# A change to a kernel

A Trainium2 kernel in raw Bass. Each change is traced through the code before it is run; then its result is given, and at the end why.

## The inputs

From the reference program:

~~~python
kernel_name = 'mk_perceiver_d1_seqx_r4_43f408'
~~~

The reference program's inputs, by name, type and shape:

~~~text
x: float32 [8, 64, 256]
ctx_1024: float32 [8, 1601, 256]
L0_xattn_Wq: float32 [256, 256]
L0_xattn_bq: float32 [256]
L0_xattn_Wk: float32 [256, 256]
L0_xattn_bk: float32 [256]
L0_xattn_Wv: float32 [256, 256]
L0_xattn_bv: float32 [256]
L0_xattn_Wo: float32 [256, 256]
L0_xattn_bo: float32 [256]
L0_attn_norm1_w: float32 [256]
L0_attn_norm2_w: float32 [256]
L0_attn_g_wq: float32 [256, 256]
L0_attn_g_kv_down: float32 [256, 64]
L0_attn_g_k_up: float32 [64, 64]
L0_attn_g_v_up: float32 [64, 64]
L0_attn_g_wo: float32 [256, 256]
L0_attn_l_wq: float32 [256, 256]
L0_attn_l_wk: float32 [256, 64]
L0_attn_l_wv: float32 [256, 64]
L0_attn_l_wo: float32 [256, 256]
L0_ffn_router_w: float32 [8, 256]
L0_ffn_router_b: float32 [8]
L0_ffn_expert_w: float32 [8, 256, 256]
L0_ffn_expert_b: float32 [8, 256]
~~~

## The kernel

This version passes the check below. Parts that the changes do not touch are left out, as marked.

~~~python
from contextlib import ExitStack
import concourse.bass as bass
import numpy as np
from concourse import mybir
F32 = mybir.dt.float32
F32R = mybir.dt.float32r
ALU = mybir.AluOpType
ACT = mybir.ActivationFunctionType
AX = mybir.AxisListType
P = 128
B, NQ, D = 8, 64, 256
T = 1601
H, DH = 16, 16
DC = D // P
HC = H // DC
PAIRS = HC // 2
TP = T + 1
NT = -(-T // P)
TLAST = T - (NT - 1) * P
NCH = 4
CH = 402
VW = DH + 1
COLS = HC * NQ
TT = B * NQ // P
LN_EPS = 1e-5
RMS_EPS = 1e-6
KV, LAT = 4, 64
E = 8
POS = 2 * NT
AHEAD = [[] for _ in range(POS)]
for _n in range(NCH):
    AHEAD[_n].append(("K", 0, _n))
AHEAD[4].append(("OUT",))
for _n, _k in enumerate((6, 7, 9, 10)):
    AHEAD[_k].append(("K", 1, _n))
for _i in range(2 * PAIRS * NCH):
    AHEAD[4 + _i // 2].append(("MAX", _i))
for _j, _k in enumerate((12, 14, 16, 18, 20, 22, 24)):
    AHEAD[_k].append(("V", _j))
for _c in range(DC):
    AHEAD[21 + _c].append(("SHIFT", _c))
ORDER = [item for at in AHEAD for item in at]
NV = -(-NT // 2)
NM = 2 * PAIRS * NCH
SPLIT_AT = (13, 16, 19, 22)
BANKS = 3
START_BANKS = BANKS + DC
OUT_ITEM = ("OUT",)
def known(b, value):
    return isinstance(b, int) and b == value
def bank_numbers(b):
    if known(b, 0):
        return {item: i % START_BANKS for i, item in enumerate(i for i in ORDER if i != OUT_ITEM)}
    return {item: i % BANKS for i, item in enumerate(ORDER)}
def bank_before(b, item):
    mine = bank_numbers(b)
    seen = list(mine)[:list(mine).index(item)]
    same = [i for i in seen if mine[i] == mine[item] and not (i == OUT_ITEM and known(b, 1))]
    if same:
        return same[-1], b
    if known(b, 0):
        return None, None
    old = bank_numbers(b - 1)
    return [i for i in old if old[i] == mine[item]][-1], b - 1
def max_piece(i):
    return i // (PAIRS * NCH), i // NCH % PAIRS, i % NCH
def cols(n, real=False):
    return slice(n * CH, min((n + 1) * CH, T if real else TP))
def rows(t):
    return TLAST if t == NT - 1 else P
def cross_attention(nc, x1, ident, head_mask, x, ctx_t, wq, bq, wk, bk, wv, bv, wo, bo):
    with ExitStack() as ctx:
        def sb(name, shape, dt=F32):
            return ctx.enter_context(nc.sbuf_tensor(name, shape, dt))
        def ps(name, shape):
            return ctx.enter_context(nc.psum_tensor(name, shape, F32))
        def sem(name):
            return ctx.enter_context(nc.semaphore(name))
        raw = sb("raw", [P, NCH, DC, CH])
        ctx_hi = [sb(f"ctx_hi{i}", [P, DC, TP], F32R) for i in range(2)]
        ctx_lo = [sb(f"ctx_lo{i}", [P, DC, TP], F32R) for i in range(2)]
        k_hi = [sb(f"k_hi{i}", [P, DC, TP], F32R) for i in range(2)]
        k_lo = [sb(f"k_lo{i}", [P, DC, TP], F32R) for i in range(2)]
        v = [sb(f"v{i}", [P, NT, H, VW]) for i in range(2)]
        probs = [sb(f"probs{i}", [P, DC, COLS]) for i in range(2)]
        q_hi = sb("q_hi", [P, DC, B * NQ], F32R)
        q_lo = sb("q_lo", [P, DC, B * NQ], F32R)
        qb_hi = [sb(f"qb_hi{i}", [P, DC, HC, NQ], F32R) for i in range(2)]
        qb_lo = [sb(f"qb_lo{i}", [P, DC, HC, NQ], F32R) for i in range(2)]
        w_hi = sb("w_hi", [P, DC, 2 * D], F32R)
        w_lo = sb("w_lo", [P, DC, 2 * D], F32R)
        wo_pad = sb("wo_pad", [P, 4, D])
        shift = [sb(f"shift{i}", [P, DC, COLS]) for i in range(2)]
        bq_col = sb("bq_col", [P, DC])
        bk_col = sb("bk_col", [P, DC])
        bv_row = sb("bv_row", [P, D])
        bo_row = sb("bo_row", [P, D])
        maxima = sb("maxima", [P, 2 * PAIRS, NCH])
        neg_max = sb("neg_max", [P, 2 * PAIRS])
        o_sb = sb("o_sb", [P, 4 * NQ])
        o_sum = sb("o_sum", [P, 4 * NQ])
        o_rec = sb("o_rec", [P, 4 * NQ])
        o_n = sb("o_n", [P, 4, NQ])
        gate = sb("gate", [P, 1])
        stats = sb("stats", [P, TT, 6])
        mv = sb("mv", [P, TT, 2])
        rstd = sb("rstd", [P, TT])
        spare = v[1][:].rearrange("p t h w -> p (t h w)")
        x_in, xn = (spare[:, i * TT * D:(i + 1) * TT * D].rearrange("p (k d) -> p k d", k=TT) for i in range(2))
        xn_t = spare[:, 2 * TT * D:3 * TT * D].rearrange("p (c q) -> p c q", c=DC)
        q_f = xn_t
        w_raw = probs[0][:]
        wq_sb = probs[1][:, 0, :].rearrange("p (c n) -> p c n", c=DC)
        scores = [ps(f"scores{i}", [P, DC, COLS]) for i in range(2)]
        work = [ps(f"work{i}", [P, 512]) for i in range(BANKS)]
        o_ps = ps("o_ps", [P, 4 * NQ])
        raw_in = [sem(f"raw_in{n}") for n in range(NCH)]
        x_loaded = sem("x_loaded")
        w_loaded = sem("w_loaded")
        b_loaded = sem("b_loaded")
        wo_loaded = sem("wo_loaded")
        consts = sem("consts")
        wo_zeroed = sem("wo_zeroed")
        v_filled = sem("v_filled")
        pads = sem("pads")
        hi_done = sem("hi_done")
        lo_done = sem("lo_done")
        dve_step = sem("dve_step")
        std_done = sem("std_done")
        var_done = sem("var_done")
        xn_done = sem("xn_done")
        xt_full = sem("xt_full")
        xt_done = sem("xt_done")
        q_full = sem("q_full")
        q_split = sem("q_split")
        w_split = sem("w_split")
        qb_ready = sem("qb_ready")
        k_full = sem("k_full")
        khi_done = sem("khi_done")
        klo_done = sem("klo_done")
        v_full = sem("v_full")
        v_done = sem("v_done")
        m_full = sem("m_full")
        m_free = sem("m_free")
        negmax_ready = sem("negmax_ready")
        shift_full = sem("shift_full")
        shift_ready = sem("shift_ready")
        s_full = sem("s_full")
        shifted = sem("shifted")
        exp_done = sem("exp_done")
        pv_done = sem("pv_done")
        o_copied = sem("o_copied")
        o_step = sem("o_step")
        o_ready = sem("o_ready")
        out_full = sem("out_full")
        out_added = sem("out_added")
        x_tok = x.rearrange("b q d -> (b q) d").rearrange("(k p) d -> p k d", p=P)
        def bank(b, item):
            return (work + [scores[0][:, c, :] for c in range(DC)])[bank_numbers(b)[item]]
        out_bank = work[bank_numbers(1)[OUT_ITEM]]
        block = ctx.enter_context(nc.Block())
        @block.sync
        def _(sp):
            sp.dma_start(x_in, x_tok).then_inc(x_loaded, 16)
            def load(b, n):
                c = cols(n, real=True)
                src = ctx_t[bass.ds(b, 1), :, c].rearrange("b (c p) t -> p (b c) t", p=P)
                sp.dma_start(raw[:, n, :, 0:c.stop - c.start], src).then_inc(raw_in[n], 16)
            sp.dma_start(w_raw[:, 0, :].rearrange("p (c n) -> p c n", c=DC),
                         wk.rearrange("(c p) n -> p c n", p=P)).then_inc(w_loaded, 16)
            load(0, 0)
            sp.dma_start(w_raw[:, 1, :].rearrange("p (c n) -> p c n", c=DC),
                         wv.rearrange("(c p) n -> p c n", p=P)).then_inc(w_loaded, 16)
            for n in range(1, NCH):
                load(0, n)
            with sp.Fori(1, B) as b:
                for n in range(NCH):
                    sp.wait_ge(lo_done, NCH * (b - 1) + n + 1)
                    load(b, n)
        @block.gpsimd
        def _(pool):
            pool.memset(ident[:], 0.0).then_inc(consts, 1)
            pool.memset(head_mask[:], 1.0).then_inc(consts, 1)
            pool.wait_ge(consts, 2)
            pool.affine_select(out=ident[:], in_=ident[:], compare_op=ALU.not_equal, fill=1.0, base=0,
                               pattern=[[-1, P]], channel_multiplier=1).then_inc(consts, 1)
            pool.affine_select(out=head_mask[:], in_=head_mask[:], compare_op=ALU.is_ge, fill=0.0, base=0,
                               pattern=[[-DH, HC]], channel_multiplier=1).then_inc(consts, 1)
            pool.wait_ge(consts, 4)
            pool.affine_select(out=head_mask[:], in_=head_mask[:], compare_op=ALU.is_ge, fill=0.0, base=DH - 1,
                               pattern=[[DH, HC]], channel_multiplier=-1).then_inc(consts, 1)
            pool.memset(wo_pad[:], 0.0).then_inc(wo_zeroed, 1)
            for i in range(2):
                pool.memset(ctx_hi[i][:, :, T:TP].bitcast(F32), 0.0).then_inc(pads, 1)
                pool.memset(ctx_lo[i][:, :, T:TP].bitcast(F32), 0.0).then_inc(pads, 1)
            pool.memset(v[0][:, :, :, DH:VW], 1.0).then_inc(v_filled, 1)
            def split_lo(b, par, n):
                c = cols(n, real=True)
                pool.wait_ge(hi_done, NCH * b + n + 1)
                pool.tensor_tensor(ctx_lo[par][:, :, c], raw[:, n, :, 0:c.stop - c.start],
                                   ctx_hi[par][:, :, c].bitcast(F32), ALU.subtract).then_inc(lo_done, 1)
            def spread_q(b, par):
                if not (known(b, 0) or known(b, 1)):
                    pool.wait_ge(s_full, NT * (b - 1))
                for c in range(DC):
                    for k, (src, dst) in enumerate(((q_hi, qb_hi[par]), (q_lo, qb_lo[par]))):
                        q = src[:, c, bass.ds(b * NQ, NQ)].bitcast(F32).unsqueeze(1).to_broadcast([P, HC, NQ])
                        m = head_mask[:].unsqueeze(2).to_broadcast([P, HC, NQ])
                        ins = pool.tensor_tensor(dst[:, c], q, m, ALU.mult)
                ins.then_inc(qb_ready, 1)
            for n in range(NCH):
                split_lo(0, 0, n)
            pool.wait_ge(q_split, 2 * DC)
            pool.wait_ge(consts, 5)
            spread_q(0, 0)
            pool.wait_ge(xn_done, 1)
            pool.memset(v[1][:, :, :, DH:VW], 1.0).then_inc(v_filled, 1)
            for n in range(NCH):
                split_lo(1, 1, n)
            def period(b, par, last=False, split=True):
                if not last:
                    spread_q(b + 1, 1 - par)
                if split:
                    for n in range(NCH):
                        split_lo(b + 2, par, n)
            period(0, 0)
            with pool.Fori(0, 2) as i:
                period(2 * i + 1, 1)
                period(2 * i + 2, 0)
            period(5, 1)
            period(6, 0, split=False)
        @block.tensor
        def _(pe):
            pe.wait_ge(consts, 3)
            pe.wait_ge(xn_done, 1)
            for c in range(DC):
                for k in range(TT):
                    ins = pe.transpose(scores[0][:, c, k * P:(k + 1) * P], xn[:, k, c * P:(c + 1) * P], ident[:])
            ins.then_inc(xt_full, 1)
            pe.wait_ge(xt_done, DC)
            pe.wait_ge(b_loaded, 16 * 5)
            for c in range(DC):
                for e in range(DC):
                    ins = pe.matmul(scores[1][:, c, :], wq_sb[:, e, c * P:(c + 1) * P], xn_t[:, e, :],
                                    start=(e == 0), stop=(e == DC - 1))
                ins.then_inc(q_full, 1)
            def bank_free(b, item):
                prev, nb = bank_before(b, item)
                if prev is None:
                    return
                if prev[0] == "K":
                    pe.wait_ge(klo_done, 2 * NCH * nb + prev[1] * NCH + prev[2] + 1)
                elif prev[0] == "V":
                    pe.wait_ge(v_done, NV * nb + prev[1] + 1)
                elif prev[0] == "SHIFT":
                    pe.wait_ge(shift_ready, DC * nb + prev[1] + 1)
                elif prev[0] == "MAX":
                    pe.wait_ge(m_free, NM * nb + prev[1] + 1)
                elif prev[0] == "OUT":
                    pe.wait_ge(out_added, nb - 1)
            def project_k(b, par, c, n):
                pe.wait_ge(lo_done, NCH * b + n + 1)
                at = cols(n)
                terms = ((w_hi, ctx_hi), (w_lo, ctx_hi), (w_hi, ctx_lo))
                for j, (w, s) in enumerate(terms):
                    for e in range(DC):
                        ins = pe.matmul(bank(b, ("K", c, n))[:, 0:at.stop - at.start], w[:, e, c * P:(c + 1) * P], s[par][:, e, at],
                                        start=(j == 0 and e == 0), stop=(j == 2 and e == DC - 1))
                ins.then_inc(k_full, 1)
            def project_v(b, par, j):
                if j == 0:
                    pe.wait_ge(lo_done, NCH * (b + 1))
                terms = ((ctx_hi, w_hi), (ctx_hi, w_lo), (ctx_lo, w_hi))
                for t in range(2 * j, min(2 * j + 2, NT)):
                    r = rows(t)
                    o = bank(b, ("V", j))[0:r, (t % 2) * D:(t % 2 + 1) * D]
                    for e in range(DC):
                        for i, (s, w) in enumerate(terms):
                            ins = pe.matmul(o, s[par][:, e, t * P:t * P + r], w[:, e, D:2 * D],
                                            start=(e == 0 and i == 0), stop=(e == DC - 1 and i == 2))
                ins.then_inc(v_full, 1)
            def max_scores(b, par, i):
                c, p, n = max_piece(i)
                if i == 0:
                    pe.wait_ge(qb_ready, b + 1)
                if i % (PAIRS * NCH) < NCH:
                    pe.wait_ge(khi_done, 2 * NCH * b + NCH * c + n + 1)
                bank_free(b, ("MAX", i))
                at = cols(n)
                q = qb_hi[par][:, c].rearrange("p h q -> p (h q)")
                pe.matmul(bank(b, ("MAX", i))[:, 0:at.stop - at.start], q[:, p * P:(p + 1) * P], k_hi[par][:, c, at],
                          start=True, stop=True).then_inc(m_full, 1)
            def ahead(b, par, item):
                if item[0] == "K":
                    bank_free(b, item)
                    project_k(b, par, item[1], item[2])
                elif item[0] == "V":
                    bank_free(b, item)
                    project_v(b, par, item[1])
                elif item[0] == "MAX":
                    max_scores(b, par, item[1])
                elif item[0] == "SHIFT":
                    bank_free(b, item)
                    pe.wait_ge(negmax_ready, b + 1)
                    for p in range(PAIRS):
                        a = item[1] * PAIRS + p
                        ins = pe.transpose(bank(b, item)[:, p * P:(p + 1) * P],
                                           neg_max[:, a:a + 1].to_broadcast([P, P]), ident[:])
                    ins.then_inc(shift_full, 1)
            def project_out(b, par):
                pe.wait_ge(o_ready, b + 1)
                for j in range(4):
                    ins = pe.matmul(out_bank[NQ * par:NQ * par + NQ, 0:D], o_n[:, j, :], wo_pad[:, j, :],
                                    start=(j == 0), stop=(j == 3))
                ins.then_inc(out_full, 1)
            def score(b, par, t):
                slot = (par * NT + t) % 2
                r = rows(t)
                if t == 0:
                    if known(b, 0):
                        pe.wait_ge(v_done, NV)
                    pe.wait_ge(klo_done, 2 * NCH * (b + 1))
                if not (known(b, 0) and t < 2):
                    pe.wait_ge(shifted, NT * b + t - 1)
                at = slice(t * P, t * P + r)
                for c in range(DC):
                    o = scores[slot][0:r, c, :]
                    qh, ql = (q[par][:, c].rearrange("p h q -> p (h q)") for q in (qb_hi, qb_lo))
                    pe.matmul(o, k_hi[par][:, c, at], qh, start=True, stop=False)
                    pe.matmul(o, k_hi[par][:, c, at], ql, start=False, stop=False)
                    ins = pe.matmul(o, k_lo[par][:, c, at], qh, start=False, stop=True)
                ins.then_inc(s_full, 1)
            def weigh(b, par, t):
                slot = (par * NT + t) % 2
                r = rows(t)
                if t % 2 == 0:
                    pe.wait_ge(v_done, NV * b + t // 2 + 1)
                if t == 0 and not known(b, 0):
                    pe.wait_ge(o_copied, b)
                pe.wait_ge(exp_done, NT * b + t + 1)
                for h in range(H):
                    g, j = h % 4, h // 4
                    c, hh = h // HC, h % HC
                    ins = pe.matmul(o_ps[32 * g:32 * g + VW, j * NQ:(j + 1) * NQ], v[par][0:r, t, h, :],
                                    probs[slot][0:r, c, hh * NQ:(hh + 1) * NQ], start=(t == 0 and j == 0),
                                    stop=(t == NT - 1), skip_group_check=True)
                ins.then_inc(pv_done, 1)
            def period(b, par, first=False, last=False):
                for t in range(NT):
                    if t < NT - 1:
                        score(b, par, t + 1)
                    elif not last:
                        score(b + 1, 1 - par, 0)
                    for k in (2 * t, 2 * t + 1):
                        if k % 2:
                            weigh(b, par, t)
                        for item in AHEAD[k]:
                            if item[0] == "OUT":
                                if not first:
                                    if last:
                                        pe.wait_ge(v_done, NV * (b + 1))
                                    else:
                                        bank_free(b + 1, item)
                                    project_out(b - 1, 1 - par)
                            elif not last:
                                ahead(b + 1, 1 - par, item)
            pe.wait_ge(w_split, 2)
            pe.wait_ge(pads, 4)
            for item in ORDER:
                if item[0] != "OUT":
                    ahead(0, 0, item)
            score(0, 0, 0)
            period(0, 0, first=True)
            pe.wait_ge(wo_loaded, 16 * 4)
            with pe.Fori(0, 2) as i:
                period(2 * i + 1, 1)
                period(2 * i + 2, 0)
            period(5, 1)
            period(6, 0)
            period(7, 1, last=True)
            pe.wait_ge(out_added, B - 1)
            project_out(B - 1, 1)
        @block.scalar
        def _(act):
            act.dma_start(wq_sb, wq.rearrange("(c p) n -> p c n", p=P)).then_inc(b_loaded, 16)
            act.dma_start(bq_col[:], bq).then_inc(b_loaded, 16)
            act.dma_start(bk_col[:], bk).then_inc(b_loaded, 16)
            act.dma_start(bv_row[:], bv.partition_broadcast(P)).then_inc(b_loaded, 16)
            act.dma_start(bo_row[:], bo.partition_broadcast(P)).then_inc(b_loaded, 16)
            act.wait_ge(wo_zeroed, 1)
            for g in range(4):
                act.dma_start(wo_pad[32 * g:32 * g + DH, :, :],
                              wo.rearrange("(j g r) n -> g r j n", g=4, r=DH)[g]).then_inc(wo_loaded, 16)
            act.wait_ge(var_done, 1)
            act.activation(rstd[:], mv[:, :, 1], ACT.Sqrt).then_inc(std_done, 1)
            act.wait_ge(b_loaded, 16 * 5)
            def keep_k_hi(b, par, c, n):
                at = cols(n)
                act.wait_ge(k_full, 2 * NCH * b + NCH * c + n + 1)
                act.activation(k_hi[par][:, c, at], bank(b, ("K", c, n))[:, 0:at.stop - at.start], ACT.Identity,
                               bias=bk_col[:, c:c + 1]).then_inc(khi_done, 1)
            def exponent(b, par, t):
                slot = (par * NT + t) % 2
                r = rows(t)
                act.wait_ge(shifted, NT * b + t + 1)
                act.activation(probs[slot][0:r], probs[slot][0:r], ACT.Exp).then_inc(exp_done, 1)
            def split_hi(b, par, n):
                c = cols(n, real=True)
                act.wait_ge(raw_in[n], 16 * (b + 1))
                act.activation(ctx_hi[par][:, :, c], raw[:, n, :, 0:c.stop - c.start],
                               ACT.Copy).then_inc(hi_done, 1)
            def period(b, par, last=False, split=True):
                for t in range(NT):
                    if t < NT - 1:
                        exponent(b, par, t + 1)
                    elif not last:
                        exponent(b + 1, 1 - par, 0)
                    for k in (2 * t, 2 * t + 1):
                        for item in AHEAD[k]:
                            if item[0] == "K" and not last:
                                keep_k_hi(b + 1, 1 - par, item[1], item[2])
                        if split and k in SPLIT_AT:
                            split_hi(b + 2, par, SPLIT_AT.index(k))
            for item in ORDER:
                if item[0] == "K":
                    keep_k_hi(0, 0, item[1], item[2])
            act.wait_ge(w_split, 2)
            act.wait_ge(q_full, DC)
            exponent(0, 0, 0)
            period(0, 0)
            with act.Fori(0, 2) as i:
                period(2 * i + 1, 1)
                period(2 * i + 2, 0)
            period(5, 1)
            period(6, 0, split=False)
            period(7, 1, last=True, split=False)
        @block.vector
        def _(dve):
            dve.wait_ge(x_loaded, 16)
            for k in range(TT):
                ins = dve.bn_stats(stats[:, k, :], x_in[:, k, :])
            ins.then_inc(dve_step, 1)
            dve.wait_ge(dve_step, 1)
            for k in range(TT):
                ins = dve.bn_aggr(mv[:, k, :], stats[:, k, :])
            ins.then_inc(dve_step, 1)
            dve.wait_ge(dve_step, 2)
            dve.tensor_scalar(mv[:, :, 1], mv[:, :, 1], LN_EPS, None, ALU.add).then_inc(var_done, 1)
            dve.wait_ge(w_loaded, 32)
            kv = "p k (c n) -> p c k n"
            w_src = w_raw.rearrange(kv, c=DC)
            dve.tensor_copy(w_hi[:].rearrange("p c (k n) -> p c k n", k=2), w_src).then_inc(w_split, 1)
            dve.wait_ge(std_done, 1)
            dve.reciprocal(rstd[:], rstd[:]).then_inc(dve_step, 1)
            dve.wait_ge(dve_step, 3)
            for k in range(TT):
                ins = dve.tensor_scalar(xn[:, k, :], x_in[:, k, :], mv[:, k, 0:1], rstd[:, k:k + 1],
                                        ALU.subtract, ALU.mult)
            ins.then_inc(xn_done, 1)
            def split_hi(b, par, n):
                c = cols(n, real=True)
                dve.wait_ge(raw_in[n], 16 * (b + 1))
                dve.tensor_copy(ctx_hi[par][:, :, c], raw[:, n, :, 0:c.stop - c.start]).then_inc(hi_done, 1)
            dve.wait_ge(w_split, 1)
            dve.tensor_tensor(w_lo[:].rearrange("p c (k n) -> p c k n", k=2), w_src,
                              w_hi[:].bitcast(F32).rearrange("p c (k n) -> p c k n", k=2),
                              ALU.subtract).then_inc(w_split, 1)
            split_hi(0, 0, 0)
            dve.wait_ge(xt_full, 1)
            for c in range(DC):
                dve.tensor_copy(xn_t[:, c, :], scores[0][:, c, :]).then_inc(xt_done, 1)
            for n in range(1, NCH):
                split_hi(0, 0, n)
            dve.wait_ge(b_loaded, 16 * 5)
            dve.tensor_tensor(x1[:], x_in, bo_row[:].unsqueeze(1).to_broadcast([P, TT, D]),
                              ALU.add).then_inc(dve_step, 1)
            dve.wait_ge(q_full, DC)
            for c in range(DC):
                dve.tensor_scalar(q_f[:, c, :], scores[1][:, c, :], bq_col[:, c:c + 1], DH ** -0.5,
                                  ALU.add, ALU.mult).then_inc(dve_step, 1)
                dve.wait_ge(dve_step, 5 + c)
                dve.tensor_copy(q_hi[:, c, :], q_f[:, c, :]).then_inc(q_split, 1)
                dve.wait_ge(q_split, 2 * c + 1)
                dve.tensor_tensor(q_lo[:, c, :], q_f[:, c, :], q_hi[:, c, :].bitcast(F32),
                                  ALU.subtract).then_inc(q_split, 1)
            def keep_k_lo(b, par, c, n):
                at = cols(n)
                dve.wait_ge(khi_done, 2 * NCH * b + NCH * c + n + 1)
                src = bank(b, ("K", c, n))[:, 0:at.stop - at.start]
                dve.scalar_tensor_tensor(k_lo[par][:, c, at], src, bk_col[:, c:c + 1],
                                         k_hi[par][:, c, at].bitcast(F32), ALU.add,
                                         ALU.subtract).then_inc(klo_done, 1)
            def keep_v(b, par, j):
                dve.wait_ge(v_full, NV * b + j + 1)
                nt = min(2, NT - 2 * j)
                r = rows(2 * j)
                dve.tensor_tensor(
                    v[par][0:r, 2 * j:2 * j + nt, :, 0:DH],
                    bank(b, ("V", j))[0:r, 0:nt * D].rearrange("p (t h d) -> p t h d", t=nt, h=H),
                    bv_row[0:r].rearrange("p (h d) -> p h d", h=H).unsqueeze(1).to_broadcast([r, nt, H, DH]),
                    ALU.add).then_inc(v_done, 1)
            def keep_max(b, i):
                c, p, n = max_piece(i)
                at = cols(n, real=True)
                dve.wait_ge(m_full, NM * b + i + 1)
                dve.tensor_reduce(maxima[:, c * PAIRS + p, n:n + 1], bank(b, ("MAX", i))[:, 0:at.stop - at.start], AX.X,
                                  ALU.max).then_inc(m_free, 1)
                if i == NM - 1:
                    dve.wait_ge(m_free, NM * (b + 1))
                    dve.tensor_reduce(neg_max[:], maxima[:], AX.X, ALU.max,
                                      negate=True).then_inc(negmax_ready, 1)
            def keep_shift(b, par, c):
                dve.wait_ge(shift_full, DC * b + c + 1)
                dve.tensor_copy(shift[par][:, c, :], bank(b, ("SHIFT", c))[:, 0:COLS]).then_inc(shift_ready, 1)
            def subtract_max(b, par, t):
                slot = (par * NT + t) % 2
                r = rows(t)
                if t == 0:
                    dve.wait_ge(shift_ready, DC * (b + 1))
                dve.wait_ge(s_full, NT * b + t + 1)
                if not (known(b, 0) and t < 2):
                    dve.wait_ge(pv_done, NT * b + t - 1)
                dve.tensor_tensor(probs[slot][0:r], scores[slot][0:r], shift[par][0:r],
                                  ALU.add).then_inc(shifted, 1)
            def ahead(b, par, item):
                if item[0] == "K":
                    keep_k_lo(b, par, item[1], item[2])
                elif item[0] == "V":
                    keep_v(b, par, item[1])
                elif item[0] == "MAX":
                    keep_max(b, item[1])
                elif item[0] == "SHIFT":
                    keep_shift(b, par, item[1])
            def finish_sums(b):
                dve.wait_ge(pv_done, NT * (b + 1))
                dve.tensor_copy(o_sb[:], o_ps[:]).then_inc(o_copied, 1)
                dve.wait_ge(o_copied, b + 1)
                dve.memset(gate[:], 0.0)
                dve.stream_shuffle(o_sum[:], o_sb[:], [DH] * 32).then_inc(o_step, 1)
                dve.wait_ge(o_step, 2 * b + 1)
                dve.reciprocal(o_rec[:], o_sum[:]).then_inc(o_step, 1)
                dve.wait_ge(o_step, 2 * b + 2)
                dve.tensor_tensor(o_n[:].rearrange("p j q -> p (j q)"), o_sb[:], o_rec[:],
                                  ALU.mult).then_inc(o_ready, 1)
            def add_out(b, par, pair):
                dve.wait_ge(out_full, b + 1)
                at = slice(NQ * par, NQ * par + NQ)
                dst = x1[at, bass.ds(pair, 1), :].rearrange("p k d -> p (k d)")
                dve.tensor_tensor(dst, out_bank[at, 0:D], dst, ALU.add).then_inc(out_added, 1)
            def period(b, par, pair, first=False, last=False):
                if not first:
                    finish_sums(b - 1)
                for k in range(POS):
                    if k % 2 == 0 and k // 2 < NT - 1:
                        subtract_max(b, par, k // 2 + 1)
                    elif k % 2 == 0 and not last:
                        subtract_max(b + 1, 1 - par, 0)
                    for item in AHEAD[k]:
                        if item[0] == "OUT":
                            if not first:
# ... lines 561 to 579 left out
def rope_table(base):
    freq = np.float32(1.0) / np.float32(base) ** (np.arange(0, DH, 2, dtype=np.float32) / np.float32(DH))
    angle = np.arange(NQ, dtype=np.float32)[:, None] * freq[None, :].astype(np.float32)
    cos, sin = np.cos(angle), np.sin(angle)
    return np.stack([np.stack([cos, cos], -1), np.stack([-sin, sin], -1)], 1).reshape(NQ, 2, DH)
def shape_constants():
    tables = np.stack([rope_table(1e6), rope_table(1e4)], 1).reshape(NQ, 4 * DH)
    causal = np.arange(NQ)[None, :] >= np.arange(NQ)[:, None]
    rank = np.broadcast_to(np.arange(E, 0, -1), (NQ, E))
    one = np.concatenate([tables, causal, rank], 1).astype(np.float32)
    return np.concatenate([one, one], 0)
def latent_layers(nc, x1, ident, head_mask, consts, norm_w, g_wq, g_down, g_up, g_wo, l_wqkv, l_wo,
                  router_w, router_b, expert_w, expert_b, out):
    with ExitStack() as ctx:
        def sb(name, shape, dt=F32):
            return ctx.enter_context(nc.sbuf_tensor(name, shape, dt))
        def ps(name, shape):
            return ctx.enter_context(nc.psum_tensor(name, shape, F32))
        sems = {}
        def S(name):
            if name not in sems:
                sems[name] = ctx.enter_context(nc.semaphore("t_" + name))
            return sems[name]
        QK = (H + KV) * DH
        QKV = (H + 2 * KV) * DH
        REP = H // KV
# ... lines 606 to 696 left out
        def _(pe):
            def turn(src, k, name, ready):
                pe.wait_ge(S(ready[0]), ready[1])
                for c in range(DC):
                    ins = pe.transpose(tp[k % 2][:, c, :], src[:, k, c * P:(c + 1) * P], ident[:])
                ins.then_inc(S(name), 1)
            for L in range(2):
# ... lines 704 to 741 left out
                for k in range(TT):
# ... lines 743 to 746 left out
                    else:
                        pe.wait_ge(S("q_bd"), n - 2)
                        pe.wait_ge(S("k_t"), n - 2)
                    for i, src in enumerate((qn, kn)):
                        for c in range(DC):
                            ins = pe.transpose(tp[k % 2][:, 2 * i + c, :], src[:, k, c * P:(c + 1) * P], ident[:])
# ... lines 753 to 906 left out
            def link(ins):
                steps[0] += 1
                ins.then_inc(S("dve_step"), 1)
                dve.wait_ge(S("dve_step"), steps[0])
# ... lines 911 to 994 left out
            def over(t):
                return t[:].unsqueeze(2).to_broadcast([P, TT, E])
# ... lines 997 to 1027 left out
def perceiver_kernel(nc, cross, latent, out):
    with ExitStack() as ctx:
        x1 = ctx.enter_context(nc.sbuf_tensor("x1", [P, TT, D], F32))
        ident = ctx.enter_context(nc.sbuf_tensor("ident", [P, P], F32))
        head_mask = ctx.enter_context(nc.sbuf_tensor("head_mask", [P, HC], F32))
        cross_attention(nc, x1, ident, head_mask, **cross)
        latent_layers(nc, x1, ident, head_mask, out=out, **latent)
def kernel(**inputs):
    from concourse import bacc
    from concourse.bass_utils import run_bass_kernel_spmd
    def of(name):
        return np.asarray(inputs[name])
# ... lines 1040 to 1061 left out
    def feed(group):
        aps = {}
        for name, a in group.items():
            a = np.ascontiguousarray(a)
            arrays[name + "_dram"] = a
            aps[name] = nc.dram_tensor(name + "_dram", a.shape, mybir.dt.from_np(a.dtype), kind="ExternalInput").ap()
        return aps
    cross, latent = feed(cross), feed(latent)
    out = nc.dram_tensor("out_dram", (B, NQ, D), F32, kind="ExternalOutput").ap()
# ... lines 1071 to 1074 left out
~~~

## The check

Each version is built for the chip and then run in the instruction-level simulator with its race detector on. The run must end, and the outputs must be finite and agree with the reference within bounds. A version can fail by a data race, a semaphore race, a deadlock, NaN or inf, wrong values, a read of memory that it has not written, or a refusal by the build. The simulator fills memory that was never written with NaN and refuses most reads of bytes that still belong to an earlier tile.

## Change 1, to the kernel above

~~~diff
--- before.py
+++ after.py
@@ -34,11 +34,11 @@
 for _n, _k in enumerate((6, 7, 9, 10)):
     AHEAD[_k].append(("K", 1, _n))
 for _i in range(2 * PAIRS * NCH):
-    AHEAD[4 + _i // 2].append(("MAX", _i))
-for _j, _k in enumerate((12, 14, 16, 18, 20, 22, 24)):
+    AHEAD[3 + _i * 5 // 8].append(("MAX", _i))
+for _j, _k in enumerate((12, 14, 16, 18, 20, 22, 23)):
     AHEAD[_k].append(("V", _j))
 for _c in range(DC):
-    AHEAD[21 + _c].append(("SHIFT", _c))
+    AHEAD[24 + _c].append(("SHIFT", _c))
 ORDER = [item for at in AHEAD for item in at]
 NV = -(-NT // 2)
 NM = 2 * PAIRS * NCH
~~~

### Trace

1. The diff, in order.
- MAX items move from position `4 + i//2` (4..19) to `3 + i*5//8` (3..22). They touch `bank(b, ("MAX", i))`, `m_full`, `m_free` and `maxima`.
- V item 6 moves from position 24 to 23. It touches `v_full`, `v_done` and its work bank.
- SHIFT items move from 21, 22 to 24, 25. They touch `shift_full`, `shift_ready`, `shift[par]` and their banks.
- `ORDER` is rebuilt from these lists, so `bank_numbers`, `bank_before` and `out_bank` change as well.

2. MAX against K. Here NT = 13, POS = 26, NM = 32. MAX 0 and 1 land on 3, MAX 2 and 3 on 4, MAX 16 on 3 + 10 = 13, and MAX 31 on 3 + 19 = 22. Could a MAX precede its K? K(0,3) is appended to position 3 before the MAX loop runs, so it comes first. K(1,n) sits at 6, 7, 9, 10, ahead of 13. The `khi_done` waits for i < 4 and i = 16..19 can therefore be met.

3. OUT. MAX 0 and 1 now precede OUT, so OUT has index 6 and `out_bank` is work[0]; earlier it was index 4, work[1]. `bank_before(b, OUT)` finds index 3, K(0,3), and waits on its `klo_done`. The next item in that bank, index 9, waits `out_added` through `bank_free`, with the `known(b, 1)` exemption stepping back to index 3. In the last period, work[0] was last used by SHIFT 0 (index 48). Its reader precedes the `shifted` increments on which earlier scores already waited. The OUT accesses close.

4. SHIFT against neg_max. The last MAX is at 22 and SHIFT at 24, with `pe.wait_ge(negmax_ready, b + 1)` in front. The source is ready. `neg_max` is written again only after 32 later MAX reductions, whose matmuls PE issues after those transposes. That holds.

5. Startup banks. For b = 0, OUT is dropped, leaving 8 + 32 + 7 + 2 = 49 items numbered modulo START_BANKS = 5. The tail is V6 at index 46 (bank 1), SHIFT 0 at 47 (bank 2) and SHIFT 1 at 48 (bank 3). The list is `work + [scores[0][:, c, :] ...]`, so bank 3 is `scores[0][:, 0, :]`. With the old lists the tail was SHIFT 0 at 45, V5 at 46, SHIFT 1 at 47 and V6 at 48: V6 was the last item and sat in bank 3.

6. Who protects that bank before `score(0, 0, 0)`? Slot is 0 and t is 0. The waits are `pe.wait_ge(v_done, NV)` = 7 and `klo_done` >= 8. The `shifted` wait is skipped by `known(b, 0) and t < 2`. `v_done` 7 comes from `keep_v` of V6, which formerly was the final item. Now V6 precedes both SHIFT items in ORDER, so `v_done` 7 says nothing about `keep_shift(0, 0, 1)`.

7. Does another semaphore order it? DVE waits `shift_full` >= 2, then copies `bank(0, ("SHIFT", 1))[:, 0:COLS]`, which is all 512 columns of `scores[0][:, 0, :]`, and increments `shift_ready`. PE waits on `shift_ready` only in `bank_free` for a successor item in `bank_numbers`, and `score` does not call it. After the SHIFT 1 transposes, PE goes straight to `pe.matmul(o, k_hi..., qh, start=True...)` on the same 2 KiB bank. Nothing orders that write after the DVE read. The Trainium skill's PSUM page makes a TensorE write with a VectorE read on one bank and quadrant a collision. The omitted DVE lines cannot add a PE wait.

8. Steady state. DVE `period(0, ...)` at k = 24 calls `subtract_max(b + 1, 1 - par, 0)` before `for item in AHEAD[k]`. For b = 0 it waits `shift_ready >= 4`, while the startup SHIFTs give only 2. The other two increments come from `keep_shift` items in AHEAD[24] and AHEAD[25], later in the same DVE stream. DVE would stop there for ever, and PE and ACT after it. Two faults exist.

9. Ranking. The startup conflict arises before the first period, on every schedule, since PE has its waits met as soon as the SHIFT transposes are issued. The deadlock at k = 24 is equally certain but arrives most of a period later. With a race detector active, the unordered access to `scores[0][:, 0, :]` should be reported first; the hang is the alternative if reports are deferred.

Verdict before the run: it fails with a data race (chance of passing: 2 in 100).

### Result

The version failed with a data race.

~~~text
PsumBankConflict: PSUM bank conflict (core 0): DVE READ(scores0) and the earlier PE WRITE(scores0) both use PSUM bank 0, partitions 0-31, and nothing orders them: the earlier instruction is PE instruction #181 and engine DVE is only synchronized with PE instructions through #178.
Prior Instruction I-526 :  PE Matmult out=[dt.float32@scores0_set:[[1024, 128], [1, 512]]] in=[dt.float32r@qb_hi0_set:[[1024, 128], [1, 512]], dt.float32r@k_lo0_set:[[3204, 128], [1, 128]]] start_tensor_calc=False stop_tensor_calc=True tile_size=(128, 128) tile_position=(0, 0) 
Current Instruction I-4554 : DVE TensorCopy wait:S[shift_full]>=2 out=[dt.float32@shift0_set+512:[[1024, 128], [1, 512]]] in=[dt.float32@scores0_set:[[1024, 128], [1, 512]]]  update:S[shift_ready]++1
~~~

## Trying a fix

Steps 5 to 7 found it: SHIFT 1 sits in bank 3, `scores[0][:, 0, :]`. PE #181 is the `k_lo` matmul of `score(0, 0, 0)`, and the DVE copy is ordered only through #178. Startup needs a `shift_ready` wait. Step 8's deadlock at k = 24 needs both SHIFT items before that position.

~~~diff
--- before.py
+++ after.py
@@ -39,5 +39,5 @@
     AHEAD[_k].append(("V", _j))
 for _c in range(DC):
-    AHEAD[24 + _c].append(("SHIFT", _c))
+    AHEAD[22 + _c].append(("SHIFT", _c))
 ORDER = [item for at in AHEAD for item in at]
 NV = -(-NT // 2)
@@ -320,4 +320,5 @@
                     if known(b, 0):
                         pe.wait_ge(v_done, NV)
+                        pe.wait_ge(shift_ready, DC)
                     pe.wait_ge(klo_done, 2 * NCH * (b + 1))
                 if not (known(b, 0) and t < 2):
~~~

`shift_ready` at 2 puts every startup read of `scores[0]` before `score(0, 0, 0)`. SHIFT at 22 and 23 follows MAX 31 and precedes `subtract_max` at k = 24. The tail becomes MAX 31, V5, SHIFT 0, V6, SHIFT 1, so `out_bank` work[0] was last used by V6, index 48, which the last period's `v_done` wait covers. The remaining risk is a cross-engine wait cycle from the new MAX positions; the orders of PE, DVE and ACT show none. Chance of passing: 90 in 100.

The patched version passed the check.

The run confirms both hunks together; neither was run alone, and the patched version was not run on a chip. The patch cures the startup race. `shift_ready` at 2 is exactly the count of SHIFT 1, so it orders no more than needed, though PE gives up any overlap of the first scores with that copy. SHIFT at 22 and 23 gives up two of the three positions of its delay. The MAX and V moves stay.

## Why change 1 failed

The deciding rule is that a bank's last reader must finish before PE writes the same bank and quadrant again. The Trainium skill's PSUM page says that the hardware does not arbitrate such an overlap: it raises `PSUM_COLLISION` and data go wrong. A chip is exposed too.

In the original kernel startup index 48 was V6, so `pe.wait_ge(v_done, NV)` covered the last user of that bank, and SHIFT 1 sat at 47, in work[2].

The trace in hindsight. The forecast in the trace was right, and steps 5 to 7 decided it. Step 9 is false in "its waits met as soon as the SHIFT transposes are issued": `v_done` 7 needs DVE's `keep_v` of V6, which may still be pending then; it does precede `keep_shift(0, 0, 1)` on DVE. The result settles the startup race and that it is reported first. Step 8's second fault follows from the printed order of `subtract_max` and the `AHEAD[k]` loop, but no run showed it. The patched version lacks it, since its SHIFT items are at 22 and 23. Step 8 leans slightly on the left-out end of DVE's `period`. The order of `keep_v` and `keep_shift` at startup, and the try's claim that the DVE order shows no wait cycle, rest on left-out DVE lines as well.

To carry over. When a schedule list is reordered and banks follow from list indices, recompute the last user of each borrowed bank and check that the next writer is ordered after that user's read: by a wait on its own semaphore, on a later one of the same in-order reader, or through a chain of waits that includes it. Also check that each moved producer still precedes its consumer on the same in-order engine.
